# A change to a kernel

A Trainium2 kernel in Tile for eight cores. Each change is traced through the code before it is run; then its result is given, and at the end why.

## The inputs

From the reference program:

~~~python
kernel_name = 'mk_seq_postln_d1_jaxref_r8_237d5a'
~~~

The reference program's inputs, by name, type and shape, before any split over the cores:

~~~text
L0_attn_x: bfloat16 [2, 1024, 512]
L0_attn_wq: bfloat16 [512, 512]
L0_attn_wk: bfloat16 [512, 512]
L0_attn_wv: bfloat16 [512, 512]
L0_attn_wo: bfloat16 [512, 512]
L0_ffn_ln_w: bfloat16 [512]
L0_ffn_gate_w: bfloat16 [1792, 512]
L0_ffn_up_w: bfloat16 [1792, 512]
L0_ffn_down_w: bfloat16 [512, 1792]
~~~

## The kernel

This version passes the check below.

~~~python
from contextlib import ExitStack
import numpy as np
import concourse.bass as bass
from concourse import mybir
BF = mybir.dt.bfloat16
F32 = mybir.dt.float32
I32 = mybir.dt.int32
AF = mybir.ActivationFunctionType
ALU = mybir.AluOpType
AX = mybir.AxisListType
GROUPS = [list(range(8))]
PSUM = bass.MemoryType.PSUM
EPS = 1e-5
NEG = -1e30
SHIFT = 64.0
FLOOR = 72.0
BOUND = 1.05
ROUNDS = ((0, 1), (2,), (3,))
NW = 256 + 3 * 896
def input_shard_spec():
    hg = ("core_a", "core_b")
    return {
        "L0_attn_wq": (hg, None),
        "L0_attn_wk": (hg, None),
        "L0_attn_wv": (hg, None),
        "L0_attn_wo": (hg, "hbm"),
        "L0_ffn_ln_w": (hg,),
        "L0_ffn_gate_w": ("hbm", hg),
        "L0_ffn_up_w": ("hbm", hg),
        "L0_ffn_down_w": (hg, "hbm"),
    }
def _tables():
    t = np.arange(1024, dtype=np.float64)
    rows = np.stack([np.cos(t), np.sin(t), -np.sin(t)])
    return np.ascontiguousarray(rows.reshape(3, 8, 128).transpose(2, 0, 1).reshape(128, 24)).astype(np.float32)
def kernel(tc, ins, outs):
    nc = tc.nc
    x = ins["L0_attn_x"]
    wq, wk, wv, wo = (ins["L0_attn_w" + s] for s in "qkvo")
    lnw, gw, uw, dw = (ins["L0_ffn_" + s] for s in ("ln_w", "gate_w", "up_w", "down_w"))
    out = outs[0]
    tab_d = nc.inline_tensor(_tables(), name="rope_tab")
    with ExitStack() as st:
        cst = st.enter_context(tc.tile_pool(name="cst", bufs=1))
        wk_pool = st.enter_context(tc.tile_pool(name="work", bufs=2))
        pp = st.enter_context(tc.tile_pool(name="probs", bufs=4))
        ps_sc = st.enter_context(tc.tile_pool(name="ps_sc", bufs=2, space=PSUM))
        ps_pv = st.enter_context(tc.tile_pool(name="ps_pv", bufs=1, space=PSUM))
        ps_mm = st.enter_context(tc.tile_pool(name="ps_mm", bufs=3, space=PSUM))
        warm = cst.tile([1, 2], F32, name="warm")
        nc.vector.memset(warm[:], 0.0)
        nc.scalar.activation(warm[:, 0:1], warm[:, 1:2], AF.Exp)
        pid = nc.sync.partition_id()
        bat = pid % 2
        xt_in = [cst.tile([128, 2, 512], BF, name=f"xin{c}") for c in range(4)]
        wqkv_n = cst.tile([128, 3, 512], BF, name="wqkv_n")
        for i, w in enumerate((wq, wk, wv)):
            nc.scalar.dma_start(out=wqkv_n[:, i, :], in_=w[:, :])
        tab = cst.tile([128, 3, 8], F32, name="tab")
        for c in range(4):
            nc.sync.dma_start(
                out=xt_in[c][:],
                in_=x[bass.ds(bat, 1), c * 256:(c + 1) * 256, :].rearrange("o (j p) f -> p (o j) f", p=128),
            )
            if c == 0:
                nc.scalar.dma_start(out=tab[:], in_=tab_d[:, :].rearrange("p (a b) -> p a b", a=3))
        lnw1 = cst.tile([128, 1], BF, name="lnw1")
        nc.sync.dma_start(out=lnw1[:], in_=lnw[:].rearrange("(p o) -> p o", o=1))
        wo_n = cst.tile([128, 256], BF, name="wo_n")
        nc.sync.dma_start(out=wo_n[:], in_=wo[:, :])
        gu_n = cst.tile([128, 2, 7, 128], BF, name="gu_n")
        nc.sync.dma_start(out=gu_n[:, 0], in_=gw[:, :].rearrange("(n p) c -> p n c", p=128))
        nc.sync.dma_start(out=gu_n[:, 1], in_=uw[:, :].rearrange("(n p) c -> p n c", p=128))
        d_n = cst.tile([128, 896], BF, name="d_n")
        nc.sync.dma_start(out=d_n[:], in_=dw[:, :])
        xres = []
        for r, chs in enumerate(ROUNDS):
            n = len(chs)
            t = cst.tile([64 * n, 512], BF, name=f"xres{r}")
            for b in range(2):
                for i, c in enumerate(chs):
                    o = (b * n + i) * 32
                    nc.sync.dma_start(out=t[o:o + 32, :], in_=x[b, bass.ds(pid * 32 + c * 256, 32), :])
            xres.append(t)
        ident = cst.tile([128, 128], BF, name="ident")
        nc.gpsimd.memset(ident[:], 1.0)
        nc.gpsimd.affine_select(ident[:], ident[:], pattern=[[1, 128]], compare_op=ALU.is_equal, fill=0.0, base=0, channel_multiplier=-1)
        aug = [cst.tile([128, 2, 2, 8, 32], BF, name=f"aug{i}") for i in range(4)]
        KT = cst.tile([128, 2, 1024], BF, name="KT")
        V = cst.tile([128, 8, 8, 17], BF, name="V")
        def zero_aug(i):
            nc.gpsimd.memset(aug[i][:].rearrange("p a b h d -> p (a b h d)").bitcast(F32), 0.0)
            nc.gpsimd.memset(aug[i][:, :, 1, :, 16:17], 1.0)
        zero_aug(0)
        nc.gpsimd.memset(V[:, :, :, 16:17], 1.0)
        for i in range(1, 4):
            zero_aug(i)
        mskT = cst.tile([128, 2, 128], BF, name="mskT")
        nc.gpsimd.memset(mskT[:], 0.0)
        nc.gpsimd.affine_select(mskT[:], mskT[:], pattern=[[0, 2], [1, 128]], compare_op=ALU.is_ge, fill=NEG, base=0, channel_multiplier=-1)
        mskS = cst.tile([128, 2, 128], BF, name="mskS")
        nc.gpsimd.memset(mskS[:], 0.0)
        nc.gpsimd.affine_select(mskS[:], mskS[:], pattern=[[0, 2], [-1, 128]], compare_op=ALU.is_ge, fill=NEG, base=0, channel_multiplier=1)
        zer = cst.tile([128, 272], BF, name="zer")
        nc.gpsimd.memset(zer[:], 0.0)
        identf = cst.tile([128, 128], F32, name="identf")
        nc.gpsimd.tensor_copy(identf[:], ident[:])
        onesf = cst.tile([8, 128], F32, name="onesf")
        nc.gpsimd.memset(onesf[:], 1.0)
        wT = cst.tile([128, 4, 384], BF, name="wT")
        def qkv_weights():
            ps = ps_sc.tile([128, 4, 4, 128], BF, tag="sc", name="ps_w")
            for i in range(3):
                for k in range(4):
                    nc.tensor.transpose(ps[:, i, k, :], wqkv_n[:, i, k * 128:(k + 1) * 128], ident[:])
            for r in range(2):
                nc.vector.tensor_copy(
                    wT[:, :, r * 128:(r + 1) * 128].rearrange("p k (i m) -> p i k m", i=2),
                    ps[:, 0:2].rearrange("p i k (m r) -> p i k m r", r=2)[:, :, :, :, r])
            nc.scalar.copy(wT[:, :, 256:384], ps[:, 2])
        kn2 = cst.tile([128, 8, 8], F32, name="kn2")
        qn2 = cst.tile([128, 4, 8], F32, name="qn2")
        xTs = {}
        def x_transpose(c):
            xT = wk_pool.tile([128, 4, 256], BF, tag="xT", bufs=3, name=f"xT{c}")
            ps = ps_mm.tile([128, 4, 256], BF, tag="mm", name=f"ps_x{c}")
            for k in range(4):
                for j in range(2):
                    nc.tensor.transpose(ps[:, k, j * 128:(j + 1) * 128], xt_in[c][:, j, k * 128:(k + 1) * 128], ident[:])
            if c == 0:
                nc.scalar.copy(xT[:, 0:2], ps[:, 0:2])
                nc.vector.tensor_copy(xT[:, 2:4], ps[:, 2:4])
            else:
                nc.scalar.copy(xT[:], ps[:])
            xTs[c] = xT
        def qkv(c):
            xT = xTs[c]
            ag = aug[c]
            pqs = ps_sc.tile([128, 2, 512], F32, tag="sc", name="ps_q0") if c == 0 else None
            for j in range(2):
                blk = 2 * c + j
                if c == 0:
                    pq = pqs[:, j, 0:384]
                else:
                    pq = ps_mm.tile([128, 384], F32, tag="mm", name=f"ps_q{blk}")[:]
                for k in range(4):
                    nc.tensor.matmul(pq, xT[:, k, j * 128:(j + 1) * 128], wT[:, k, :], start=(k == 0), stop=(k == 3))
                A = wk_pool.tile([128, 256], F32, tag="rotA", name=f"rotA{blk}")
                nc.scalar.activation(A[:], pq[:, 0:256], AF.Copy, scale=tab[:, 0, blk:blk + 1])
                agv = ag[:, j].rearrange("p s h d -> p (s h) d")
                nc.vector.scalar_tensor_tensor(
                    agv[:, :, 0:8], pq[:, 128:256].rearrange("p (m i) -> p m i", i=8), tab[:, 2, blk:blk + 1],
                    A[:, 0:128].rearrange("p (m i) -> p m i", i=8), op0=ALU.mult, op1=ALU.add)
                nc.vector.scalar_tensor_tensor(
                    agv[:, :, 8:16], pq[:, 0:128].rearrange("p (m i) -> p m i", i=8), tab[:, 1, blk:blk + 1],
                    A[:, 128:256].rearrange("p (m i) -> p m i", i=8), op0=ALU.mult, op1=ALU.add)
                nc.scalar.copy(V[:, blk, :, 0:16], pq[:, 256:384].rearrange("p (h d) -> p h d", h=8))
        def norms(c):
            for j in range(2):
                blk = 2 * c + j
                agv = aug[c][:, j].rearrange("p s h d -> p (s h) d")
                sq = wk_pool.tile([128, 16, 16], F32, tag="sq", name=f"sq{blk}")
                lo = 0 if c > 1 else 8
                nc.gpsimd.tensor_mul(sq[:, lo:, :], agv[:, lo:, 0:16], agv[:, lo:, 0:16])
                w = 8
                while w >= 1:
                    nc.gpsimd.tensor_add(sq[:, lo:, 0:w], sq[:, lo:, 0:w], sq[:, lo:, w:2 * w])
                    w //= 2
                nc.gpsimd.tensor_copy(kn2[:, blk, :], sq[:, 8:16, 0])
                if c > 1:
                    nc.gpsimd.tensor_copy(qn2[:, blk - 4, :], sq[:, 0:8, 0])
        def k_transpose(c):
            ag = aug[c]
            psk = ps_mm.tile([128, 2, 256], BF, tag="mm", name=f"ps_kT{c}")
            for j in range(2):
                for g in range(2):
                    nc.tensor.transpose(
                        psk[:, g, j * 128:(j + 1) * 128],
                        ag[:, j, 1, 4 * g:4 * g + 4, :].rearrange("p h d -> p (h d)"), ident[:])
            nc.scalar.copy(KT[:, :, c * 256:(c + 1) * 256], psk[:])
        QTs = [cst.tile([128, 2, 256], BF, name=f"QT{c}") for c in range(4)]
        def q_transpose(c, nm, eng=None):
            if nm == "a":
                QT = wk_pool.tile([128, 2, 256], BF, tag="QTa", name=f"QTa{c}")
            else:
                QT = QTs[c]
            ps = ps_mm.tile([128, 2, 256], BF, tag="mm", name=f"ps_qT{nm}{c}")
            for j in range(2):
                for g in range(2):
                    nc.tensor.transpose(
                        ps[:, g, j * 128:(j + 1) * 128],
                        aug[c][:, j, 0, 4 * g:4 * g + 4, :].rearrange("p h d -> p (h d)"), ident[:])
            (eng or (nc.vector.tensor_copy if c < 2 else nc.scalar.copy))(QT[:], ps[:])
            return QT
        def tile_mm(o, lhsT, rhs, j, start):
            r = slice(32 * j, 32 * j + 32)
            nc.tensor.matmul(o, lhsT[r], rhs[r], start=start, stop=True, tile_position=(32 * j, 0), skip_group_check=True)
        def rowmax(c, QT):
            for j in range(2):
                nblk = 2 * c + j + 1
                mx = wk_pool.tile([128, 2, 2, 4], F32, tag="mx", name=f"mx{c}{j}")
                parts = 0
                for k0 in range(0, nblk, 4):
                    W = 128 * min(4, nblk - k0)
                    diag = 128 * k0 + W == 128 * nblk
                    for gs in ([(0, 1)] if W <= 256 else [(0,), (1,)]):
                        for p in range(2):
                            n = len(gs)
                            sc = ps_sc.tile([128, 2, 512], F32, tag="sc", name=f"mx{c}_{j}_{k0}_{gs[0]}_{p}")
                            v = sc[:, :, 0:n * W].rearrange("p e (g w) -> p e g w", g=n)
                            if diag:
                                for e in range(2):
                                    nc.tensor.matmul(v[:, e, :, W - 128:W], ident[:], mskS[:, 0:n, :], start=True, stop=True, skip_group_check=True)
                            for i, g in enumerate(gs):
                                for e in range(2):
                                    tile_mm(v[:, e, i, :], QT[:, g, j * 128:(j + 1) * 128], KT[:, g, k0 * 128:k0 * 128 + W], 2 * p + e, not diag)
                            nc.vector.tensor_reduce(
                                mx[:, parts, gs[0]:gs[0] + n, 2 * p:2 * p + 2].rearrange("p g e -> p e g"), v, axis=AX.X, op=ALU.max)
                            yield 1.1
                    parts += 1
                m = mx[:, 0].rearrange("p g h -> p (g h)")
                if parts == 2:
                    nc.vector.tensor_max(m, m, mx[:, 1].rearrange("p g h -> p (g h)"))
                nc.vector.tensor_tensor(aug[c][:, j, 0, :, 16], aug[c][:, j, 0, :, 16], m, op=ALU.subtract)
        flag = cst.tile([1, 1], I32, name="flag")
        def bounds():
            kh = wk_pool.tile([128, 8], F32, tag="kh", name="kh")
            nc.vector.tensor_reduce(kh[:], kn2[:].rearrange("p b h -> p h b"), axis=AX.X, op=ALU.max)
            yield 0
            pk = ps_mm.tile([8, 128], F32, tag="mm", name="ps_k")
            nc.tensor.transpose(pk[:], kh[:], identf[:])
            km = wk_pool.tile([8, 1], F32, tag="km", name="km")
            nc.vector.reduce_max(km[:], pk[:], axis=AX.X)
            kd = wk_pool.tile([8, 8], F32, tag="kd", name="kd")
            nc.vector.tensor_scalar(kd[:], identf[0:8, 0:8], km[:], None, op0=ALU.mult)
            yield 0.2
            pb = ps_mm.tile([128, 8], F32, tag="mm", name="ps_kb")
            nc.tensor.matmul(pb[:], onesf[:], kd[:], start=True, stop=True)
            nq = wk_pool.tile([128, 4, 8], F32, tag="nq", name="nq")
            nc.vector.tensor_tensor(nq[:], qn2[:], pb[:].unsqueeze(1).to_broadcast([128, 4, 8]), op=ALU.mult)
            sd = wk_pool.tile([128, 4, 8], I32, tag="sd", name="sd")
            nc.vector.tensor_scalar(sd[:], nq[:].bitcast(I32), 0.5, float(0x1FBD1DF5), op0=ALU.mult, op1=ALU.add)
            smx = wk_pool.tile([128, 2, 2, 8], F32, tag="smx", name="smx")
            for c in (2, 3):
                nc.vector.tensor_scalar(
                    aug[c][:, :, 0, :, 16], sd[:, 2 * c - 4:2 * c - 2, :].bitcast(F32), -BOUND, 4.0 * SHIFT, op0=ALU.mult, op1=ALU.add)
            yield 0
            for c in (2, 3):
                q_transpose(c, "b")
            yield 0.8
            for p in range(2):
                ps = ps_sc.tile([128, 2, 512], F32, tag="sc", name=f"ps_s{p}")
                for o in range(8):
                    QT, j, g = QTs[2 + o // 4], o // 2 % 2, o % 2
                    for e in range(2):
                        tile_mm(ps[:, e, o * 32:o * 32 + 32], QT[:, g, j * 128:(j + 1) * 128], KT[:, g, 0:32], 2 * p + e, True)
                nc.vector.tensor_reduce(smx[:, p], ps[:, :, 0:256].rearrange("p e (a k) -> p e a k", k=32), axis=AX.X, op=ALU.max)
                yield 0.5
            mn = wk_pool.tile([128, 1], F32, tag="mn", name="mn")
            nc.vector.tensor_reduce(mn[:], smx[:].rearrange("p a e b -> p (a e b)"), axis=AX.X, op=ALU.min)
            yield 0.5
            pm = ps_mm.tile([1, 128], F32, tag="mm", name="ps_m")
            nc.tensor.transpose(pm[:], mn[:], identf[:])
            m1 = wk_pool.tile([1, 1], F32, tag="m1", name="m1")
            nc.vector.tensor_reduce(m1[:], pm[:], axis=AX.X, op=ALU.min)
            nc.vector.tensor_scalar(flag[:], m1[:], -4.0 * FLOOR, None, op0=ALU.is_lt)
        def scores(c, kp, g, ps):
            diag = kp == c
            scs = [ps_sc.tile([128, 2, 512], F32, tag="sc", name=f"sc{c}_{kp}_{g}_{p}") for p in ps]
            if diag:
                for sc in scs:
                    for e in range(2):
                        nc.tensor.matmul(
                            sc[:, e, :].rearrange("p (a b) -> p a b", a=2)[:, :, 0:128], ident[:], mskT[:],
                            start=True, stop=True, skip_group_check=True)
            for i in range(2):
                kb = 2 * kp + i
                q0 = 128 if (diag and i == 1) else 0
                for p, sc in zip(ps, scs):
                    for e in range(2):
                        tile_mm(sc[:, e, i * 256:i * 256 + 256 - q0], KT[:, g, kb * 128:kb * 128 + 128], QTs[c][:, g, q0:256], 2 * p + e, not diag)
            return scs
        def probs(c, kp, g, ps, scs):
            W = 384 if kp == c else 512
            Ps = []
            for p, sc in zip(ps, scs):
                P = pp.tile([128, 2, 512], BF, tag="P", name=f"P{c}_{kp}_{g}_{p}")
                nc.scalar.activation(P[:, :, 0:W], sc[:, :, 0:W], AF.Exp, scale=0.25)
                Ps.append(P)
            return Ps
        def values(c, kp, g, ps, Ps, pv):
            diag = kp == c
            for p, P in zip(ps, Ps):
                for e in range(2):
                    h = 4 * g + 2 * p + e
                    for i in range(2):
                        for q in range(2):
                            if diag and i == 1 and q == 0:
                                continue
                            col = i * 256 + (0 if (diag and i == 1) else q * 128)
                            nc.tensor.matmul(
                                pv[:, q, h, :], P[:, e, col:col + 128], V[:, 2 * kp + i, h, :],
                                start=False, stop=True, skip_group_check=True)
        def finish(c, pv, send):
            rec = wk_pool.tile([128, 2, 8], F32, tag="rec", name=f"rec{c}")
            nc.vector.reciprocal(rec[:], pv[:, :, :, 16])
            O = wk_pool.tile([128, 2, 8, 16], BF, tag="O", name=f"O{c}")
            nc.vector.tensor_tensor(O[:], pv[:, :, :, 0:16], rec[:].unsqueeze(3).to_broadcast([128, 2, 8, 16]), op=ALU.mult)
            po = ps_mm.tile([128, 8, 32], BF, tag="mm", name=f"ps_o{c}")
            for q in range(2):
                nc.tensor.transpose(po[:, 4 * q:4 * q + 4, :].rearrange("p s t -> p (s t)"), O[:, q].rearrange("p h d -> p (h d)"), ident[:])
            nc.vector.tensor_copy(send, po[:])
        wsh = cst.tile([128, NW], BF, name="wsh")
        WT = cst.tile([128, 8, NW], BF, name="WT")
        lw = cst.tile([128, 1], F32, name="lw")
        def woT(k):
            return WT[:, :, 0:256].rearrange("p (n h) (a c) -> p h a n c", h=2, a=2)[:, k // 2, k % 2]
        def guT(s, k, i):
            o = 256 + s * 896 + (i % 7) * 128
            return WT[:, 2 * k + i // 7, o:o + 128]
        def dT(i):
            o = 2048 + (i % 7) * 128
            return WT[:].rearrange("p (n h) f -> p h n f", h=2)[:, i // 7, :, o:o + 128]
        def prep_weights():
            nc.vector.tensor_copy(lw[:], lnw1[:])
            ps = ps_mm.tile([128, 2, 128], BF, tag="mm", name="ps_wo")
            for a in range(2):
                nc.tensor.transpose(ps[:, a, :], wo_n[:, a * 128:(a + 1) * 128], ident[:])
            nc.vector.tensor_copy(wsh[:, 0:256], ps[:].rearrange("p a c -> p (a c)"))
            for s in range(2):
                ps = ps_mm.tile([128, 896], BF, tag="mm", name=f"ps_gu{s}")
                for n in range(7):
                    nc.tensor.transpose(ps[:, n * 128:(n + 1) * 128], gu_n[:, s, n, :], ident[:])
                nc.vector.tensor_scalar(wsh[:, 256 + s * 896:256 + (s + 1) * 896], ps[:], lw[:], None, op0=ALU.mult)
            ps = ps_mm.tile([128, 896], BF, tag="mm", name="ps_d")
            for n in range(7):
                nc.tensor.transpose(ps[:, n * 128:(n + 1) * 128], d_n[:, n * 128:(n + 1) * 128], ident[:])
            nc.vector.tensor_scalar(wsh[:, 2048:2944], ps[:], 0.5, None, op0=ALU.mult)
        def rsqrt(v, T, n, nm):
            y = wk_pool.tile([128, n], F32, tag="nw_y" + nm[:1], name="nw_y" + nm)[0:T, :]
            nc.vector.tensor_scalar(y.bitcast(I32), v.bitcast(I32), -0.5, float(0x5F3759DF), op0=ALU.mult, op1=ALU.add)
            for it in range(2):
                t = wk_pool.tile([128, n], F32, tag="nw_t" + nm[:1], name=f"nw_t{nm}{it}")[0:T, :]
                nc.vector.tensor_mul(t, y, y)
                nc.vector.tensor_mul(t, t, v)
                nc.vector.tensor_scalar(t, t, -0.5, 1.5, op0=ALU.mult, op1=ALU.add)
                nc.vector.tensor_mul(y, y, t)
            return y
        def stats(ps, T, n, nm):
            sts = wk_pool.tile([128, 6], F32, tag="st" + nm[:1], name="st" + nm)
            nc.vector.bn_stats(sts[0:T], ps)
            mv = wk_pool.tile([128, 2], F32, tag="mv" + nm[:1], name="mv" + nm)
            nc.vector.bn_aggr(mv[0:T], sts[0:T])
            ve = wk_pool.tile([128, n], F32, tag="ve" + nm[:1], name="ve" + nm)
            nc.vector.tensor_scalar(ve[0:T, 0:1], mv[0:T, 1:2], 1.0, EPS, op0=ALU.mult, op1=ALU.add)
            if n > 1:
                nc.vector.tensor_scalar(ve[0:T, 1:2], mv[0:T, 1:2], 1.0 + EPS, EPS * EPS, op0=ALU.mult, op1=ALU.add)
            r = rsqrt(ve[0:T], T, n, nm)
            nb = wk_pool.tile([128, n], F32, tag="nb" + nm[:1], name="nb" + nm)
            nc.vector.tensor_scalar(nb[0:T], r, mv[0:T, 0:1], -1.0, op0=ALU.mult, op1=ALU.mult)
            return r, nb[0:T], mv[0:T, 0:1]
        def ffn(r, recv, osb):
            T = 64 * len(ROUNDS[r])
            py = ps_mm.tile([128, 512], F32, tag="mm", name=f"ps_y{r}")
            nc.tensor.matmul(py[0:T], ident[0:T, 0:T], xres[r][:], start=True, stop=False)
            for k in range(4):
                nc.tensor.matmul(py[0:T], recv[:, 2 * k:2 * k + 2].rearrange("p b c t -> p (b c t)"), woT(k), start=False, stop=(k == 3))
            yield 1.3
            rr, nb, mean = stats(py[0:T], T, 2, f"a{r}")
            nx = wk_pool.tile([128, 512], BF, tag="nx", name=f"nx{r}")
            nc.scalar.activation(nx[0:T], py[0:T], AF.Identity, scale=rr[:, 1:2], bias=nb[:, 1:2])
            x1 = wk_pool.tile([128, 512], BF, tag="x1", name=f"x1{r}")
            nc.vector.tensor_scalar(x1[0:T], py[0:T], mean, rr[:, 0:1], op0=ALU.subtract, op1=ALU.mult)
            yield -3.5
            pt = ps_mm.tile([128, 4, T], BF, tag="mm", name=f"ps_nx{r}")
            for k in range(4):
                nc.tensor.transpose(pt[:, k, :], nx[0:T, k * 128:(k + 1) * 128], ident[0:T, 0:T])
            nxT = wk_pool.tile([128, 4, T], BF, tag="nxT", name=f"nxT{r}")
            nc.vector.tensor_copy(nxT[:], pt[:])
            yield 0.3
            yield -0.4
            aT = wk_pool.tile([128, 14, T], BF, tag="aT", name=f"aT{r}")
            step = 4 if T == 128 else 7
            p2 = None
            for i0 in range(0, 14, step):
                n = min(step, 14 - i0)
                pg = ps_mm.tile([128, step, T], F32, tag="mm", name=f"ps_G{r}{i0}")
                for i in range(n):
                    for k in range(4):
                        nc.tensor.matmul(pg[:, i, :], guT(0, k, i0 + i), nxT[:, k, :], start=(k == 0), stop=(k == 3))
                    yield 0.25 if T == 128 else 0.2
                th = wk_pool.tile([128, step, T], F32, tag="th", name=f"th{r}{i0}")
                nc.scalar.activation(th[:, 0:n], pg[:, 0:n], AF.Tanh, scale=0.5)
                nc.vector.scalar_tensor_tensor(th[:, 0:n], th[:, 0:n], 1.0, pg[:, 0:n], op0=ALU.add, op1=ALU.mult)
                pu = ps_mm.tile([128, step, T], F32, tag="mm", name=f"ps_U{r}{i0}")
                for i in range(n):
                    for k in range(4):
                        nc.tensor.matmul(pu[:, i, :], guT(1, k, i0 + i), nxT[:, k, :], start=(k == 0), stop=(k == 3))
                    yield 0.25 if T == 128 else 0.2
                nc.vector.tensor_mul(aT[:, i0:i0 + n, :], th[:, 0:n], pu[:, 0:n])
            p2 = ps_mm.tile([128, 512], F32, tag="mm", name=f"ps_y2{r}")
            nc.tensor.matmul(p2[0:T], ident[0:T, 0:T], x1[0:T], start=True, stop=False)
            for i in range(14):
                nc.tensor.matmul(p2[0:T], aT[:, i, :], dT(i), start=False, stop=(i == 13))
                yield 0.26
            r2, nb2, mean2 = stats(p2[0:T], T, 1, f"b{r}")
            nc.scalar.activation(osb[:], p2[0:T], AF.Identity, scale=r2[:, 0:1], bias=nb2[:, 0:1])
        send = [cst.tile([128, 8, len(cs), 32], BF, name=f"send{r}") for r, cs in enumerate(ROUNDS)]
        recv = [cst.tile([128, 8, len(cs), 32], BF, name=f"recv{r}") for r, cs in enumerate(ROUNDS)]
        osb = [cst.tile([64 * len(cs), 512], BF, name=f"osb{r}") for r, cs in enumerate(ROUNDS)]
        gath = [cst.tile([64 * len(cs), 8, 512], BF, name=f"gath{r}") for r, cs in enumerate(ROUNDS)]
        with tc.collective(replica_groups=GROUPS, shared_outs=[t[:] for t in recv + gath + [WT]], sems=7) as cc:
            def exchange_weights():
                inc = cc.remote_dma_broadcast_einops(WT[:], wsh[:], remote_sem=cc.sems[6], repeat="R p f -> S p R f")
                cc.wait_inc(cc.sems[6], inc, acquire=[WT[:]])
            def exchange_in(r):
                inc = cc.remote_dma_broadcast_einops(
                    recv[r][:].rearrange("p s c t -> p s (c t)"), send[r][:].rearrange("p s c t -> p s (c t)"),
                    remote_sem=cc.sems[r], rearrange="R p S t -> S p R t")
                cc.wait_inc(cc.sems[r], inc, acquire=[recv[r][:]])
            def exchange_out(r):
                inc = cc.remote_dma_broadcast_einops(gath[r][:], osb[r][:], remote_sem=cc.sems[3 + r], repeat="R p f -> S p R f")
                cc.wait_inc(cc.sems[3 + r], inc, acquire=[gath[r][:]])
                n = len(ROUNDS[r])
                for b in range(2):
                    for i, c in enumerate(ROUNDS[r]):
                        o = (b * n + i) * 32
                        nc.sync.dma_start(
                            out=out[b, c * 256:(c + 1) * 256, :].rearrange("(s t) f -> t s f", t=32),
                            in_=gath[r][o:o + 32, :, :])
            def attend(chunks, wide):
                todo = [(c, kp, g, ps) for c in chunks for kp in [c] + list(range(c)) for g in range(2)
                        for ps in ([(0, 1)] if wide else [(0,), (1,)])]
                ahead = 1 if wide else 2
                scs = [scores(*todo[u]) for u in range(min(ahead, len(todo)))]
                pv = None
                for u, unit in enumerate(todo):
                    c = unit[0]
                    Ps = probs(*unit, scs[u])
                    if u + ahead < len(todo):
                        scs.append(scores(*todo[u + ahead]))
                    if pv is None:
                        pv = ps_pv.tile([128, 2, 8, 17], F32, tag="pv", name=f"pv{c}")
                        nc.tensor.matmul(pv[:].rearrange("p a b d -> p (a b d)"), zer[:, 0:128], zer[:], start=True, stop=True, skip_group_check=True)
                    values(*unit, Ps, pv)
                    if u + 1 == len(todo) or todo[u + 1][0] != c:
                        r = [c in cs for cs in ROUNDS].index(True)
                        finish(c, pv, send[r][:, :, ROUNDS[r].index(c), :])
                        if c == ROUNDS[r][-1]:
                            exchange_in(r)
                        pv = None
                    if wide:
                        yield (0.5 if unit[1] == c else 1.2)
                    else:
                        yield (0.0 if unit[1] == c else 0.3)
            def chain(*gens):
                for g in gens:
                    yield from g
            def merge(main, filler, hold=0.0):
                now, ready, debt = 0.0, hold, 0.0
                alive = True
                for slack in main:
                    now += slack + 0.8
                    debt -= slack
                    while alive and debt < 0 and now >= ready:
                        try:
                            cost = next(filler)
                        except StopIteration:
                            alive = False
                            break
                        if cost < 0:
                            ready = now - cost
                        else:
                            debt += cost
                    debt = max(debt, -1.5)
                return filler
            def drain(gen):
                for _ in gen:
                    pass
            def ffn_round(r):
                yield from ffn(r, recv[r], osb[r])
                exchange_out(r)
            with tc.manual_schedule(engines={mybir.EngineType.PE}):
                qkv_weights()
                x_transpose(0)
                x_transpose(1)
                qkv(0)
                x_transpose(2)
                qa0 = q_transpose(0, "a")
                k_transpose(0)
                qkv(1)
                rm = rowmax(0, qa0)
                next(rm)
                next(rm)
                x_transpose(3)
                drain(rm)
                qa1 = q_transpose(1, "a")
                k_transpose(1)
                prep_weights()
                exchange_weights()
                q_transpose(0, "b")
                norms(0)
                norms(1)
                def later():
                    for c in (2, 3):
                        qkv(c)
                        norms(c)
                        yield 2.5
                    k_transpose(2)
                    k_transpose(3)
                    yield 0.5
                a0 = attend((0,), False)
                rm = rowmax(1, qa1)
                for _ in a0:
                    next(rm)
                    next(rm)
                drain(rm)
                lt = later()
                next(lt)
                q_transpose(1, "b")
                next(lt)
                a1 = attend((1,), False)
                f = merge(a1, chain(lt, bounds()))
                drain(f)
                need = nc.values_load(flag[:], engines=[mybir.EngineType.PE, mybir.EngineType.DVE], min_val=0, max_val=1)
                with tc.If(need > 0):
                    for c in (2, 3):
                        drain(rowmax(c, QTs[c]))
                        q_transpose(c, "b", nc.vector.tensor_copy)
                f = merge(attend((2, 3), True), chain(ffn_round(0), ffn_round(1)), 3.0)
                drain(f)
                drain(ffn_round(2))
~~~

## The check

Each version is built for the chip and then run in the instruction-level simulator with its race detector on. The run must end, and the outputs must be finite and agree with the reference within bounds. A version can fail by a data race, a semaphore race, a deadlock, NaN or inf, wrong values, a read of memory that it has not written, or a refusal by the build. The simulator fills memory that was never written with NaN and refuses most reads of bytes that still belong to an earlier tile. Tile gives a tile its slot at its first write; tiles of one tag take their slots in the order in which the code first writes them, while other ready work may be reordered; a deadlock over slots is found when the kernel is built.

## Change 1, to the kernel above

~~~diff
--- before.py
+++ after.py
@@ -15,7 +15,7 @@
 SHIFT = 64.0
 FLOOR = 72.0
 BOUND = 1.05
-ROUNDS = ((0, 1), (2,), (3,))
+ROUNDS = ((0, 2), (1,), (3,))
 NW = 256 + 3 * 896
 def input_shard_spec():
     hg = ("core_a", "core_b")
@@ -49,6 +49,8 @@
         ps_mm = st.enter_context(tc.tile_pool(name="ps_mm", bufs=3, space=PSUM))
         warm = cst.tile([1, 2], F32, name="warm")
         nc.vector.memset(warm[:], 0.0)
+        zer = cst.tile([128, 272], BF, name="zer")
+        nc.vector.memset(zer[:], 0.0)
         nc.scalar.activation(warm[:, 0:1], warm[:, 1:2], AF.Exp)
         pid = nc.sync.partition_id()
         bat = pid % 2
@@ -101,8 +103,6 @@
         mskS = cst.tile([128, 2, 128], BF, name="mskS")
         nc.gpsimd.memset(mskS[:], 0.0)
         nc.gpsimd.affine_select(mskS[:], mskS[:], pattern=[[0, 2], [-1, 128]], compare_op=ALU.is_ge, fill=NEG, base=0, channel_multiplier=1)
-        zer = cst.tile([128, 272], BF, name="zer")
-        nc.gpsimd.memset(zer[:], 0.0)
         identf = cst.tile([128, 128], F32, name="identf")
         nc.gpsimd.tensor_copy(identf[:], ident[:])
         onesf = cst.tile([8, 128], F32, name="onesf")
@@ -114,12 +114,11 @@
                 for k in range(4):
                     nc.tensor.transpose(ps[:, i, k, :], wqkv_n[:, i, k * 128:(k + 1) * 128], ident[:])
             for r in range(2):
-                nc.vector.tensor_copy(
+                (nc.vector.tensor_copy if r else nc.scalar.copy)(
                     wT[:, :, r * 128:(r + 1) * 128].rearrange("p k (i m) -> p i k m", i=2),
                     ps[:, 0:2].rearrange("p i k (m r) -> p i k m r", r=2)[:, :, :, :, r])
             nc.scalar.copy(wT[:, :, 256:384], ps[:, 2])
-        kn2 = cst.tile([128, 8, 8], F32, name="kn2")
-        qn2 = cst.tile([128, 4, 8], F32, name="qn2")
+        n2 = cst.tile([128, 8, 16], F32, name="n2")
         xTs = {}
         def x_transpose(c):
             xT = wk_pool.tile([128, 4, 256], BF, tag="xT", bufs=3, name=f"xT{c}")
@@ -130,45 +129,43 @@
             if c == 0:
                 nc.scalar.copy(xT[:, 0:2], ps[:, 0:2])
                 nc.vector.tensor_copy(xT[:, 2:4], ps[:, 2:4])
+            elif c == 1:
+                nc.vector.tensor_copy(xT[:], ps[:])
             else:
                 nc.scalar.copy(xT[:], ps[:])
             xTs[c] = xT
-        def qkv(c):
-            xT = xTs[c]
-            ag = aug[c]
-            pqs = ps_sc.tile([128, 2, 512], F32, tag="sc", name="ps_q0") if c == 0 else None
-            for j in range(2):
-                blk = 2 * c + j
-                if c == 0:
-                    pq = pqs[:, j, 0:384]
-                else:
-                    pq = ps_mm.tile([128, 384], F32, tag="mm", name=f"ps_q{blk}")[:]
-                for k in range(4):
-                    nc.tensor.matmul(pq, xT[:, k, j * 128:(j + 1) * 128], wT[:, k, :], start=(k == 0), stop=(k == 3))
-                A = wk_pool.tile([128, 256], F32, tag="rotA", name=f"rotA{blk}")
-                nc.scalar.activation(A[:], pq[:, 0:256], AF.Copy, scale=tab[:, 0, blk:blk + 1])
-                agv = ag[:, j].rearrange("p s h d -> p (s h) d")
-                nc.vector.scalar_tensor_tensor(
-                    agv[:, :, 0:8], pq[:, 128:256].rearrange("p (m i) -> p m i", i=8), tab[:, 2, blk:blk + 1],
-                    A[:, 0:128].rearrange("p (m i) -> p m i", i=8), op0=ALU.mult, op1=ALU.add)
-                nc.vector.scalar_tensor_tensor(
-                    agv[:, :, 8:16], pq[:, 0:128].rearrange("p (m i) -> p m i", i=8), tab[:, 1, blk:blk + 1],
-                    A[:, 128:256].rearrange("p (m i) -> p m i", i=8), op0=ALU.mult, op1=ALU.add)
-                nc.scalar.copy(V[:, blk, :, 0:16], pq[:, 256:384].rearrange("p (h d) -> p h d", h=8))
-        def norms(c):
-            for j in range(2):
-                blk = 2 * c + j
-                agv = aug[c][:, j].rearrange("p s h d -> p (s h) d")
-                sq = wk_pool.tile([128, 16, 16], F32, tag="sq", name=f"sq{blk}")
-                lo = 0 if c > 1 else 8
-                nc.gpsimd.tensor_mul(sq[:, lo:, :], agv[:, lo:, 0:16], agv[:, lo:, 0:16])
-                w = 8
-                while w >= 1:
-                    nc.gpsimd.tensor_add(sq[:, lo:, 0:w], sq[:, lo:, 0:w], sq[:, lo:, w:2 * w])
-                    w //= 2
-                nc.gpsimd.tensor_copy(kn2[:, blk, :], sq[:, 8:16, 0])
-                if c > 1:
-                    nc.gpsimd.tensor_copy(qn2[:, blk - 4, :], sq[:, 0:8, 0])
+        pqs, As = {}, {}
+        def qkv_mm(c, j):
+            blk = 2 * c + j
+            pq = (ps_sc if c == 0 else ps_mm).tile([128, 512], F32, tag="sc" if c == 0 else "mm", name=f"ps_q{blk}")
+            for k in range(4):
+                nc.tensor.matmul(pq[:, 0:384], xTs[c][:, k, j * 128:(j + 1) * 128], wT[:, k, :], start=(k == 0), stop=(k == 3))
+            A = wk_pool.tile([128, 256], F32, tag="rotA", name=f"rotA{blk}")
+            nc.scalar.activation(A[:], pq[:, 0:256], AF.Copy, scale=tab[:, 0, blk:blk + 1])
+            nc.scalar.copy(V[:, blk, :, 0:16], pq[:, 256:384].rearrange("p (h d) -> p h d", h=8))
+            pqs[blk], As[blk] = pq, A
+        def rotate(c, j):
+            blk = 2 * c + j
+            pq, A = pqs[blk], As[blk]
+            agv = aug[c][:, j].rearrange("p s h d -> p (s h) d")
+            nc.vector.scalar_tensor_tensor(
+                agv[:, :, 0:8], pq[:, 128:256].rearrange("p (m i) -> p m i", i=8), tab[:, 2, blk:blk + 1],
+                A[:, 0:128].rearrange("p (m i) -> p m i", i=8), op0=ALU.mult, op1=ALU.add)
+            nc.vector.scalar_tensor_tensor(
+                agv[:, :, 8:16], pq[:, 0:128].rearrange("p (m i) -> p m i", i=8), tab[:, 1, blk:blk + 1],
+                A[:, 128:256].rearrange("p (m i) -> p m i", i=8), op0=ALU.mult, op1=ALU.add)
+        sqs = {}
+        def squares(c, j):
+            blk = 2 * c + j
+            lo = 0 if c > 1 else 8
+            agv = aug[c][:, j].rearrange("p s h d -> p (s h) d")
+            sq = wk_pool.tile([128, 16, 16], F32, tag="sq", bufs=4, name=f"sq{blk}")
+            nc.gpsimd.tensor_mul(sq[:, lo:, :], agv[:, lo:, 0:16], agv[:, lo:, 0:16])
+            sqs[blk] = sq
+        def norms(c, j):
+            blk = 2 * c + j
+            lo = 0 if c > 1 else 8
+            nc.vector.tensor_reduce(n2[:, blk, lo:], sqs[blk][:, lo:, :], axis=AX.X, op=ALU.add)
         def k_transpose(c):
             ag = aug[c]
             psk = ps_mm.tile([128, 2, 256], BF, tag="mm", name=f"ps_kT{c}")
@@ -198,7 +195,7 @@
         def rowmax(c, QT):
             for j in range(2):
                 nblk = 2 * c + j + 1
-                mx = wk_pool.tile([128, 2, 2, 4], F32, tag="mx", name=f"mx{c}{j}")
+                mx = wk_pool.tile([128, 2, 2, 4], F32, tag="mx" if c < 2 else "mxf", name=f"mx{c}{j}")
                 parts = 0
                 for k0 in range(0, nblk, 4):
                     W = 128 * min(4, nblk - k0)
@@ -225,7 +222,7 @@
         flag = cst.tile([1, 1], I32, name="flag")
         def bounds():
             kh = wk_pool.tile([128, 8], F32, tag="kh", name="kh")
-            nc.vector.tensor_reduce(kh[:], kn2[:].rearrange("p b h -> p h b"), axis=AX.X, op=ALU.max)
+            nc.vector.tensor_reduce(kh[:], n2[:, :, 8:16].rearrange("p b h -> p h b"), axis=AX.X, op=ALU.max)
             yield 0
             pk = ps_mm.tile([8, 128], F32, tag="mm", name="ps_k")
             nc.tensor.transpose(pk[:], kh[:], identf[:])
@@ -237,7 +234,7 @@
             pb = ps_mm.tile([128, 8], F32, tag="mm", name="ps_kb")
             nc.tensor.matmul(pb[:], onesf[:], kd[:], start=True, stop=True)
             nq = wk_pool.tile([128, 4, 8], F32, tag="nq", name="nq")
-            nc.vector.tensor_tensor(nq[:], qn2[:], pb[:].unsqueeze(1).to_broadcast([128, 4, 8]), op=ALU.mult)
+            nc.vector.tensor_tensor(nq[:], n2[:, 4:8, 0:8], pb[:].unsqueeze(1).to_broadcast([128, 4, 8]), op=ALU.mult)
             sd = wk_pool.tile([128, 4, 8], I32, tag="sd", name="sd")
             nc.vector.tensor_scalar(sd[:], nq[:].bitcast(I32), 0.5, float(0x1FBD1DF5), op0=ALU.mult, op1=ALU.add)
             smx = wk_pool.tile([128, 2, 2, 8], F32, tag="smx", name="smx")
@@ -322,43 +319,47 @@
             o = 2048 + (i % 7) * 128
             return WT[:].rearrange("p (n h) f -> p h n f", h=2)[:, i // 7, :, o:o + 128]
         def prep_weights():
-            nc.vector.tensor_copy(lw[:], lnw1[:])
+            nc.gpsimd.tensor_copy(lw[:], lnw1[:])
             ps = ps_mm.tile([128, 2, 128], BF, tag="mm", name="ps_wo")
             for a in range(2):
                 nc.tensor.transpose(ps[:, a, :], wo_n[:, a * 128:(a + 1) * 128], ident[:])
-            nc.vector.tensor_copy(wsh[:, 0:256], ps[:].rearrange("p a c -> p (a c)"))
+            nc.scalar.copy(wsh[:, 0:256], ps[:].rearrange("p a c -> p (a c)"))
+            yield
             for s in range(2):
                 ps = ps_mm.tile([128, 896], BF, tag="mm", name=f"ps_gu{s}")
                 for n in range(7):
                     nc.tensor.transpose(ps[:, n * 128:(n + 1) * 128], gu_n[:, s, n, :], ident[:])
-                nc.vector.tensor_scalar(wsh[:, 256 + s * 896:256 + (s + 1) * 896], ps[:], lw[:], None, op0=ALU.mult)
+                nc.scalar.activation(wsh[:, 256 + s * 896:256 + (s + 1) * 896], ps[:], AF.Copy, scale=lw[:])
+                yield
             ps = ps_mm.tile([128, 896], BF, tag="mm", name="ps_d")
             for n in range(7):
                 nc.tensor.transpose(ps[:, n * 128:(n + 1) * 128], d_n[:, n * 128:(n + 1) * 128], ident[:])
-            nc.vector.tensor_scalar(wsh[:, 2048:2944], ps[:], 0.5, None, op0=ALU.mult)
-        def rsqrt(v, T, n, nm):
-            y = wk_pool.tile([128, n], F32, tag="nw_y" + nm[:1], name="nw_y" + nm)[0:T, :]
-            nc.vector.tensor_scalar(y.bitcast(I32), v.bitcast(I32), -0.5, float(0x5F3759DF), op0=ALU.mult, op1=ALU.add)
-            for it in range(2):
-                t = wk_pool.tile([128, n], F32, tag="nw_t" + nm[:1], name=f"nw_t{nm}{it}")[0:T, :]
-                nc.vector.tensor_mul(t, y, y)
-                nc.vector.tensor_mul(t, t, v)
-                nc.vector.tensor_scalar(t, t, -0.5, 1.5, op0=ALU.mult, op1=ALU.add)
-                nc.vector.tensor_mul(y, y, t)
-            return y
+            nc.scalar.activation(wsh[:, 2048:2944], ps[:], AF.Copy, scale=0.5)
+            yield
         def stats(ps, T, n, nm):
             sts = wk_pool.tile([128, 6], F32, tag="st" + nm[:1], name="st" + nm)
             nc.vector.bn_stats(sts[0:T], ps)
             mv = wk_pool.tile([128, 2], F32, tag="mv" + nm[:1], name="mv" + nm)
             nc.vector.bn_aggr(mv[0:T], sts[0:T])
-            ve = wk_pool.tile([128, n], F32, tag="ve" + nm[:1], name="ve" + nm)
-            nc.vector.tensor_scalar(ve[0:T, 0:1], mv[0:T, 1:2], 1.0, EPS, op0=ALU.mult, op1=ALU.add)
-            if n > 1:
-                nc.vector.tensor_scalar(ve[0:T, 1:2], mv[0:T, 1:2], 1.0 + EPS, EPS * EPS, op0=ALU.mult, op1=ALU.add)
-            r = rsqrt(ve[0:T], T, n, nm)
-            nb = wk_pool.tile([128, n], F32, tag="nb" + nm[:1], name="nb" + nm)
-            nc.vector.tensor_scalar(nb[0:T], r, mv[0:T, 0:1], -1.0, op0=ALU.mult, op1=ALU.mult)
-            return r, nb[0:T], mv[0:T, 0:1]
+            w = wk_pool.tile([128, 4, n], F32, tag="ve" + nm[:1], name="ve" + nm)[0:T]
+            v, hv, y, t = (w[:, i, :] for i in range(4))
+            for i, (m, e) in enumerate(((1.0, EPS), (1.0 + EPS, EPS * EPS))[0:n]):
+                nc.vector.tensor_scalar(v[:, i:i + 1], mv[0:T, 1:2], m, e, op0=ALU.mult, op1=ALU.add)
+            nc.vector.tensor_scalar(y.bitcast(I32), v.bitcast(I32), -0.5, float(0x5F3759DF), op0=ALU.mult, op1=ALU.add)
+            nc.vector.tensor_scalar(hv, v, -0.5, None, op0=ALU.mult)
+            for _ in range(2):
+                for i in range(n):
+                    nc.vector.scalar_tensor_tensor(t[:, i:i + 1], y[:, i:i + 1], y[:, i:i + 1], hv[:, i:i + 1], op0=ALU.mult, op1=ALU.mult)
+                nc.vector.scalar_tensor_tensor(y, t, 1.5, y, op0=ALU.add, op1=ALU.mult)
+            return y, mv[0:T, 0:1]
+        def normalize(o, ps, mean, r, split):
+            T = o.shape[0]
+            if split:
+                nb = wk_pool.tile([128, 1], F32, tag="nb", bufs=4, name="nb")[0:T]
+                nc.vector.tensor_scalar(nb, r, mean, -1.0, op0=ALU.mult, op1=ALU.mult)
+                nc.scalar.activation(o[:, 256:512], ps[:, 256:512], AF.Identity, scale=r, bias=nb)
+            n = 256 if split else 512
+            nc.vector.tensor_scalar(o[:, 0:n], ps[:, 0:n], mean, r, op0=ALU.subtract, op1=ALU.mult)
         def ffn(r, recv, osb):
             T = 64 * len(ROUNDS[r])
             py = ps_mm.tile([128, 512], F32, tag="mm", name=f"ps_y{r}")
@@ -366,11 +367,12 @@
             for k in range(4):
                 nc.tensor.matmul(py[0:T], recv[:, 2 * k:2 * k + 2].rearrange("p b c t -> p (b c t)"), woT(k), start=False, stop=(k == 3))
             yield 1.3
-            rr, nb, mean = stats(py[0:T], T, 2, f"a{r}")
+            rr, mean = stats(py[0:T], T, 2, f"a{r}")
+            last = r == len(ROUNDS) - 1
             nx = wk_pool.tile([128, 512], BF, tag="nx", name=f"nx{r}")
-            nc.scalar.activation(nx[0:T], py[0:T], AF.Identity, scale=rr[:, 1:2], bias=nb[:, 1:2])
+            normalize(nx[0:T], py[0:T], mean, rr[:, 1:2], last)
             x1 = wk_pool.tile([128, 512], BF, tag="x1", name=f"x1{r}")
-            nc.vector.tensor_scalar(x1[0:T], py[0:T], mean, rr[:, 0:1], op0=ALU.subtract, op1=ALU.mult)
+            normalize(x1[0:T], py[0:T], mean, rr[:, 0:1], False)
             yield -3.5
             pt = ps_mm.tile([128, 4, T], BF, tag="mm", name=f"ps_nx{r}")
             for k in range(4):
@@ -403,8 +405,8 @@
             for i in range(14):
                 nc.tensor.matmul(p2[0:T], aT[:, i, :], dT(i), start=False, stop=(i == 13))
                 yield 0.26
-            r2, nb2, mean2 = stats(p2[0:T], T, 1, f"b{r}")
-            nc.scalar.activation(osb[:], p2[0:T], AF.Identity, scale=r2[:, 0:1], bias=nb2[:, 0:1])
+            r2, mean2 = stats(p2[0:T], T, 1, f"b{r}")
+            normalize(osb[:], p2[0:T], mean2, r2[:, 0:1], last)
         send = [cst.tile([128, 8, len(cs), 32], BF, name=f"send{r}") for r, cs in enumerate(ROUNDS)]
         recv = [cst.tile([128, 8, len(cs), 32], BF, name=f"recv{r}") for r, cs in enumerate(ROUNDS)]
         osb = [cst.tile([64 * len(cs), 512], BF, name=f"osb{r}") for r, cs in enumerate(ROUNDS)]
@@ -480,53 +482,74 @@
             def ffn_round(r):
                 yield from ffn(r, recv[r], osb[r])
                 exchange_out(r)
-            with tc.manual_schedule(engines={mybir.EngineType.PE}):
+            eng = mybir.EngineType
+            with tc.manual_schedule(engines={eng.PE, eng.Activation, eng.DVE, eng.Pool}):
+                dm = ps_pv.tile([128, 272], F32, tag="pv", name="dummy")
+                def keep_warm(n):
+                    for _ in range(n):
+                        nc.tensor.matmul(dm[:], zer[:, 0:128], zer[:], start=True, stop=True, skip_group_check=True)
+                keep_warm(10)
                 qkv_weights()
                 x_transpose(0)
                 x_transpose(1)
-                qkv(0)
+                keep_warm(3)
+                qkv_mm(0, 0)
+                qkv_mm(0, 1)
+                rotate(0, 0)
+                rotate(0, 1)
                 x_transpose(2)
                 qa0 = q_transpose(0, "a")
                 k_transpose(0)
-                qkv(1)
+                qkv_mm(1, 0)
                 rm = rowmax(0, qa0)
                 next(rm)
                 next(rm)
-                x_transpose(3)
+                rotate(1, 0)
+                qkv_mm(1, 1)
+                next(rm)
+                rotate(1, 1)
+                squares(0, 0)
+                squares(0, 1)
                 drain(rm)
+                q_transpose(0, "b")
+                wp = prep_weights()
+                next(wp)
                 qa1 = q_transpose(1, "a")
                 k_transpose(1)
-                prep_weights()
-                exchange_weights()
-                q_transpose(0, "b")
-                norms(0)
-                norms(1)
+                next(wp)
+                squares(1, 0)
+                squares(1, 1)
+                rm = rowmax(1, qa1)
                 def later():
+                    drain(wp)
+                    exchange_weights()
+                    x_transpose(3)
                     for c in (2, 3):
-                        qkv(c)
-                        norms(c)
-                        yield 2.5
-                    k_transpose(2)
-                    k_transpose(3)
-                    yield 0.5
-                a0 = attend((0,), False)
-                rm = rowmax(1, qa1)
-                for _ in a0:
+                        for j in range(2):
+                            qkv_mm(c, j)
+                            yield
+                            rotate(c, j)
+                            squares(c, j)
+                        yield
+                        k_transpose(c)
+                    for c in range(4):
+                        for j in range(2):
+                            norms(c, j)
+                lt = later()
+                for _ in attend((0,), False):
+                    next(lt)
+                drain(lt)
+                for _ in bounds():
                     next(rm)
-                    next(rm)
-                drain(rm)
-                lt = later()
-                next(lt)
-                q_transpose(1, "b")
-                next(lt)
-                a1 = attend((1,), False)
-                f = merge(a1, chain(lt, bounds()))
-                drain(f)
-                need = nc.values_load(flag[:], engines=[mybir.EngineType.PE, mybir.EngineType.DVE], min_val=0, max_val=1)
+                need = nc.values_load(flag[:], engines=[eng.PE, eng.DVE], min_val=0, max_val=1)
                 with tc.If(need > 0):
                     for c in (2, 3):
                         drain(rowmax(c, QTs[c]))
                         q_transpose(c, "b", nc.vector.tensor_copy)
-                f = merge(attend((2, 3), True), chain(ffn_round(0), ffn_round(1)), 3.0)
+                for _ in attend((2,), False):
+                    next(rm, None)
+                drain(rm)
+                q_transpose(1, "b")
+                f = merge(attend((1, 3), True), chain(ffn_round(0), ffn_round(1)), 3.0)
                 drain(f)
                 drain(ffn_round(2))
~~~

### Trace

1. The hunks in order.
 - `ROUNDS` becomes `((0, 2), (1,), (3,))`.
 - `zer` moves earlier and is set by VectorE.
 - One `wT` copy goes to ScalarE.
 - `kn2`/`qn2` become `n2` [128,8,16].
 - `xT1` is copied by VectorE.
 - `qkv` splits into `qkv_mm` and `rotate`, with tags `sc`/`mm` and `rotA`.
 - `norms` splits into `squares` (Pool, tag `sq`, bufs=4) and a VectorE reduce.
 - `rowmax` uses tag `mxf` for c >= 2.
 - `bounds` reads `n2`.
 - `prep_weights` becomes a generator on ScalarE.
 - `rsqrt` is folded into `stats`, and `normalize` is added.
 - The driver fixes order on four engines, adds the `dummy` tile in tag `pv`, and reorders everything.

2. `ROUNDS`. The sizes 2, 1, 1 are unchanged, so `xres`, `send`, `recv`, `osb` and `gath` keep their shapes. Does any place assume chunks 0 and 1? `xres` rows are `(b * n + i) * 32` with x rows at `c * 256`. `send` uses `ROUNDS[r].index(c)`, so c=2 gives column 1. The output loop stores `gath` rows `o` to chunk `c`. All go through the tuple. `exchange_in(0)` fires at c=2, after `attend((0,))` filled column 0. For `(1, 3)`, c=1 fires round 1 and c=3 round 2. All three are sent once.

3. PSUM. `ps_sc` is 2 x 4096 B (4 banks), `ps_mm` 3 banks, `ps_pv` 1 bank: 8. `dm` is 272 x 4 = 1088 B, one bank. Its last use is `keep_warm(3)`, before `pv0`, so the single slot frees. Its operand `zer` is written by the VectorE memset.

4. The copy `nc.scalar.copy` into `wT` has shape [128,2,4,64] on both sides, a partition plus three dims. ScalarE may read bf16 PSUM at element alignment and it writes SBUF. r=0 goes to columns 0:128 and r=1 to 128:256, as before.

5. `qkv_mm`/`rotate`. In c=0, two `sc` tiles and two `rotA` tiles are live, exactly the slots; `ps_w` has been copied out by then. (1,0) is rotated before `qkv_mm(1, 1)`. `later` rotates each block before the next `qkv_mm`. At most one `pq` stays in `mm` across a yield. `xT3` is the fourth tile of three slots, and `xT0` was last read by `qkv_mm(0, 1)`. These close.

6. `sq` has four slots, but all eight `squares` precede the first `norms`. Is it a deadlock? Blocks 0 to 3 fill the slots. Block 4 on Pool holds until `norms(0, 0)` on VectorE. Ahead of that on VectorE stand `rotate(2, *)`, `rotate(3, *)`, and chunk 0's `finish`. Each needs PE, ScalarE and the early `aug` memsets, none a Pool instruction behind block 4. `k_transpose` needs only rotated data. So VectorE reaches norms 0 to 3, four slots free, squares 4 to 7 run, and norms 4 to 7 follow. `exchange_weights` stands ahead of block 4, and each core sends before it waits. With order fixed per engine there is no cycle. A stricter global order is not shown by the lines.

7. `n2`. Blocks 0 to 3 write 8:16, blocks 4 to 7 write 0:16. `kh` reads 8:16 of all blocks; `nq` reads blocks 4:8, 0:8. Every byte read is written. The reduce over 16 fp32 squares replaces the halving tree, and its output is fp32.

8. Generator counts. `rowmax(0)` has 2 + 2 yields: three `next` calls and a drain. `prep_weights`: two `next` calls, then a drain ahead of `exchange_weights`, so all of `wsh` is written. `attend((0,))` yields 4 times against 6 in `later`. `bounds` yields 7 times (kh, kd, smx, transposes, two p, mn); `rowmax(1)` yields 4 + 4 = 8. No bare `next` reaches the end.

9. Tiles across the `If`. After seven steps of `rowmax(1)`, its `mx` tile for j=1 is live, while its `sc` tiles are already reduced. Inside, `mxf` avoids asking for that slot, and the `sc` and `mm` slots are free. The body uses only PE and VectorE, which both load `need`.

10. `attend((2,), False)` with `next(rm, None)`. At a yield two score tiles are live, u+1 and u+2, and `rm` asks for a third `sc` slot. Does PE block for good? Its matmul waits for exp(u+1) on ScalarE. That exp needs scores already queued earlier on PE, and a `P` slot out of four whose reader, values(u-3), is also earlier. ScalarE has nothing from `rm` ahead of it. The exp runs, `rm` writes, VectorE reduces, and scores(u+3) takes a freed slot. This closes even with ScalarE order fixed.

11. Data for queries. `q_transpose(0, "b")` comes after the drained `rowmax(0)` subtracts, and `q_transpose(1, "b")` after the drain of `rowmax(1)`, before `attend((1, 3))`. QTs 2 and 3 come from `bounds`. `attend((2,))` reads all KT and V blocks up to 5, which `later` completed.

12. `prep_weights`: `lw` is copied by Pool from SBUF to SBUF, legal, then used as a [128,1] fp32 scale. Copy with such a scale computes func(scale*in). The 0.5 factor is kept.

13. `stats`: t = y*y*hv = -0.5*v*y*y, then y = (t+1.5)*y, the same Newton step, twice. For n=2 the scalar operand is taken column by column, as a per-partition pointer requires. `hv` is written before use and `w` is 4n fp32. Returned `y` columns 0 and 1 go to x1 and nx, as before.

14. `normalize` with split: ScalarE writes 256:512 with bias -mean*r, VectorE writes 0:256, so the row is complete. Both read one PSUM bank; the Trainium skill (PSUM) says two engines on one bank and quadrant collide, even reads. The tile dependencies order same-bank pairs of two engines, so the accesses serialize.

15. Final merge. Slacks of `attend((1, 3))` give now = 1.3, 2.6, 4.6, so with hold 3.0 filler starts at the third unit; the chunk 1 `finish` is in the fourth. `ffn_round(0)` costs about 12, so `ffn(1)` cannot be emitted before `exchange_in(1)`. Wide mode holds two `sc` tiles and frees both before the next pair. In `mm`, the FFN holds one or two tiles and `ps_o` the third.

16. Weighing. No certain fault was found. The riskiest accesses are the fifth `sq` write before any `norms` and the third `sc` tile in `attend((2,))`. Both resolve because the releasing instructions, `norms(0, 0)` and exp(u+1), depend on nothing queued behind the blocked instruction on its own engine. The forecast is a pass, with slot deadlock at build as the residual risk.

Verdict before the run: it passes the check (chance of passing: 77 in 100).

### Result

The version passed the check.

## Why change 1 passed

A near version deadlocked:

~~~text
concourse.bass_interp.DeadlockException: Deadlock detected!
Tile mx20_704 (needed by I-703, BassTileConditionalBlock from kernel.py::545) is waiting for a slot of tag 'mx' of pool 'work' (bufs=2); only 1 of that tag's slots is held (by mx11_648), but this control-flow block can't start until as many are free as its body uses.
If the tiles on a line above must be live at the same time, raise bufs= for their tag or give some of them another tag.
Core 0, ins I-873, InstMatmult from kernel.py::270 deadlocked waiting for instruction I-859, InstMatmult from kernel.py::210 to start in instruction I-873
[cut]
~~~

From that version to this one:

~~~diff
--- before.py
+++ after.py
@@ -196,5 +196,5 @@
             for j in range(2):
                 nblk = 2 * c + j + 1
-                mx = wk_pool.tile([128, 2, 2, 4], F32, tag="mx", name=f"mx{c}{j}")
+                mx = wk_pool.tile([128, 2, 2, 4], F32, tag="mx" if c < 2 else "mxf", name=f"mx{c}{j}")
                 parts = 0
                 for k0 in range(0, nblk, 4):
~~~

The easiest place to break is the state that crosses `tc.If(need > 0)`. `bounds` yields seven times, so `next(rm)` runs seven of the eight units of `rowmax(1, qa1)`: four for j=0 and three for j=1. The last unit, the final reads of `mx11` and the `aug` subtract come only after the block, through `next(rm, None)`. So `mx11` stays held across the `If`.

The body calls `rowmax(c, QTs[c])` for c=2 and 3, which makes four tiles, mx20 to mx31. In the near version they use tag `mx` with two slots. Its message says mx20 needs a slot, one slot is held by `mx11_648`, and "this control-flow block can't start until as many are free as its body uses".

The only differing line is `tag="mx" if c < 2 else "mxf"`. It gives the body its own two slots, so `mx11` blocks nothing. The message names I-873 and I-859 as matmuls from kernel.py::270 and kernel.py::210; by the hunk's line numbers the second is the mask matmul in `rowmax`. That they stand for work after the block and work inside it is likely.

In the kernel before the change, `drain(rm)` finished `rowmax(1)` before the `If`, so one tag was enough.

On a chip. No chip run of this version is shown, and a pass in the simulator leaves that open.

The trace in hindsight. The forecast was right. Step 9 decided it: it saw the j=1 `mx` tile live across the `If` and named `mxf` as the tag that avoids the conflict. Its count rests on step 8, and seven yields against eight recounts correctly. Step 16 ranked two other waits as riskier than this one. The pass settles both at build and in the simulator: the fifth `sq` write, and the third `sc` tile, which `rm` asks for only once in `attend((2,), False)`. It also settles step 6's doubt about a stricter order for this build.

To carry over. When a generator is left suspended across a `tc.If`, list the tiles it still holds and compare their tags with those used in the body. For the tiles that its body first writes, the block, as the message puts it, can't start until as many slots of the tag are free as its body uses.
